# A change to a kernel

A Trainium2 kernel in Tile for eight cores. Each change is traced through the code before it is run; then its result is given, and at the end why.

## The reference

~~~python
import numpy as np
import jax
import jax.numpy as jnp
def _softmax(x, axis=-1):
    return jax.nn.softmax(x, axis=axis)
def _gelu(x):
    return jax.nn.gelu(x, approximate=True)
def _silu(x):
    return jax.nn.silu(x)
def _sigmoid(x):
    return jax.nn.sigmoid(x)
def _layernorm(x, axis=-1, eps=1e-05):
    m = jnp.mean(x, axis=axis, keepdims=True)
    v = jnp.var(x, axis=axis, keepdims=True)
    return (x - m) / jnp.sqrt(v + eps)
def _scatter_add(tgt, idx, src, axis=0):
    return tgt.at[idx].add(src)
def _segment_sum(src, seg, n):
    return jax.ops.segment_sum(src, seg, n)
kernel_name = 'mk_xattn_seq_d1_seqx_r2_07db13'
def setup_float32(seed: int=0):
    np.random.seed(seed)
    _w = jnp.asarray
    def _rec_inputs():
        import jax
        import jax.numpy as jnp
        _rk = jax.random.key(0)
        x = -7.109e-05 + 0.9999 * jax.random.normal(jax.random.fold_in(_rk, 1), (8, 224, 512), jnp.float32)
        _lenS = 224 - jax.random.randint(jax.random.fold_in(_rk, 7), (8,), 0, max(1, 224 // 4) + 1, jnp.int32)
        _lenS2 = 750 - jax.random.randint(jax.random.fold_in(_rk, 8), (8,), 0, max(1, 750 // 4) + 1, jnp.int32)
        _ctx_1024P = jax.random.normal(jax.random.fold_in(_rk, 11), (8, 16, 512), jnp.float32)
        _ctx_1024c = jax.random.dirichlet(jax.random.fold_in(_rk, 511), 0.3 * jnp.ones((16,), jnp.float32), (8, 750))
        _ctx_1024t = jnp.einsum('bsk,bkd->bsd', _ctx_1024c, _ctx_1024P)
        _ctx_1024t = _ctx_1024t * jax.lax.rsqrt(jnp.mean(jnp.square(_ctx_1024t)) + 1e-12) * 0.953939
        ctx_1024 = -5.72187e-05 + 0.999849 * (_ctx_1024t + 0.3 * jax.random.normal(jax.random.fold_in(_rk, 611), (8, 750, 512), jnp.float32))
        return (x, ctx_1024)
    x, ctx_1024 = _rec_inputs()
    def _L0_xattn_setup():
        import jax, jax.numpy as jnp
        import numpy as np
        TOPK = 10
        NUM_HEADS = 16
        key = jax.random.key(0)
        ks = jax.random.split(key, 8)
        B, N, S, D = (32, 1024, 1024, 512)
        sc = 1.0 / np.sqrt(D)
        return {'base_hidden': jax.random.normal(ks[0], (B, N, D), jnp.float32), 'scaffold_hidden': jax.random.normal(ks[1], (B, S, D), jnp.float32), 'in_proj_w': jax.random.normal(ks[2], (3 * D, D), jnp.float32) * sc, 'in_proj_b': jax.random.normal(ks[3], (3 * D,), jnp.float32) * 0.02, 'out_w': jax.random.normal(ks[4], (D, D), jnp.float32) * sc, 'out_b': jax.random.normal(ks[5], (D,), jnp.float32) * 0.02, 'score_w': jax.random.normal(ks[6], (1, D), jnp.float32) * sc, 'score_b': jax.random.normal(ks[7], (1,), jnp.float32) * 0.02}
    _L0_xattn_all = _L0_xattn_setup()
    _L0_xattn_in = {k: v for k, v in _L0_xattn_all.items() if k in ('in_proj_w', 'in_proj_b', 'out_w', 'out_b', 'score_w', 'score_b')}
    del _L0_xattn_all
    return {'x': x, 'ctx_1024': ctx_1024, 'L0_xattn_in_proj_w': _L0_xattn_in['in_proj_w'], 'L0_xattn_in_proj_b': _L0_xattn_in['in_proj_b'], 'L0_xattn_out_w': _L0_xattn_in['out_w'], 'L0_xattn_out_b': _L0_xattn_in['out_b'], 'L0_xattn_score_w': _L0_xattn_in['score_w'], 'L0_xattn_score_b': _L0_xattn_in['score_b']}
def reference_float32(x, ctx_1024, L0_xattn_in_proj_w, L0_xattn_in_proj_b, L0_xattn_out_w, L0_xattn_out_b, L0_xattn_score_w, L0_xattn_score_b):
    import jax
    import jax.numpy as jnp
    def _L0_xattn_ref(base_hidden, scaffold_hidden, in_proj_w, in_proj_b, out_w, out_b, score_w, score_b):
        import jax, jax.numpy as jnp
        import numpy as np
        TOPK = 10
        NUM_HEADS = 16
        B, N, D = base_hidden.shape
        H = NUM_HEADS
        dh = D // H
        scores = jnp.einsum('bnd,d->bn', base_hidden, score_w[0]) + score_b[0]
        _, topk_idx = jax.lax.top_k(scores, TOPK)
        sparse_hidden = jnp.take_along_axis(base_hidden, topk_idx[:, :, None], axis=1)
        Wq, Wk, Wv = jnp.split(in_proj_w, 3, axis=0)
        bq, bk, bv = jnp.split(in_proj_b, 3)
        q = (sparse_hidden @ Wq.T + bq).reshape(B, TOPK, H, dh).transpose(0, 2, 1, 3)
        k = (scaffold_hidden @ Wk.T + bk).reshape(B, -1, H, dh).transpose(0, 2, 1, 3)
        v = (scaffold_hidden @ Wv.T + bv).reshape(B, -1, H, dh).transpose(0, 2, 1, 3)
        scale = 1.0 / np.sqrt(dh).astype(np.float32)
        logits = jnp.einsum('bhqd,bhkd->bhqk', q, k) * scale
        attn = jax.nn.softmax(logits, axis=-1)
        o = jnp.einsum('bhqk,bhkd->bhqd', attn, v).transpose(0, 2, 1, 3).reshape(B, TOPK, D)
        attn_out = o @ out_w.T + out_b
        return base_hidden.at[jnp.arange(B)[:, None], topk_idx].set(attn_out)
    x = _L0_xattn_ref(x, ctx_1024, L0_xattn_in_proj_w, L0_xattn_in_proj_b, L0_xattn_out_w, L0_xattn_out_b, L0_xattn_score_w, L0_xattn_score_b)
    return x
_drawn_inputs = setup_float32
def setup_float32(seed=0):
    import zlib
    import numpy as np
    out = dict(_drawn_inputs(seed))
    spreads = {}
    factors = {'L0_xattn_in_proj_b': 8.0, 'L0_xattn_out_b': 8.0}
    for name, (base, spread) in spreads.items():
        noise = np.random.default_rng([zlib.crc32(name.encode()), seed]).standard_normal(out[name].shape)
        drawn = base * np.exp(spread * noise) if base else spread * noise
        out[name] = jnp.asarray(drawn.astype(out[name].dtype))
    for name, factor in factors.items():
        out[name] = (out[name] * factor).astype(out[name].dtype)
    return out
def setup_inputs():
    return {k: jnp.asarray(v).astype(jnp.bfloat16) for k, v in setup_float32(0).items()}
def reference(**inputs):
    out = reference_float32(**{k: v.astype(jnp.float32) for k, v in inputs.items()})
    return jax.tree.map(lambda v: v.astype(jnp.bfloat16), out)
~~~

## The kernel

This version passes the check below.

~~~python
import numpy as np
import concourse.bass as bass
import concourse.tile as tile
from concourse import mybir
BF = mybir.dt.bfloat16
F32 = mybir.dt.float32
U32 = mybir.dt.uint32
I32 = mybir.dt.int32
ALU = mybir.AluOpType
ACTF = mybir.ActivationFunctionType
AX = mybir.AxisListType
ET = mybir.EngineType
B, N, D, S, H, DH, K = 8, 224, 512, 750, 16, 32, 10
NT = 112
NC, KC = 6, 125
LIMIT = 60.0
def input_shard_spec():
    eight = ("core_a", "core_b", "hbm")
    return {"ctx_1024": (eight, None, None), "L0_xattn_out_w": (("core_a", "core_b"), "hbm")}
def kernel(tc, ins, outs):
    nc = tc.nc
    x, ctx = ins["x"], ins["ctx_1024"]
    w_in, b_in = ins["L0_xattn_in_proj_w"], ins["L0_xattn_in_proj_b"]
    w_out, b_out = ins["L0_xattn_out_w"], ins["L0_xattn_out_b"]
    w_sc = ins["L0_xattn_score_w"]
    out = outs[0]
    outf = out[:, :, :].rearrange("b n d -> (b n) d")
    scale = float(1.0 / np.sqrt(np.float32(DH)))
    v, a, pe, gp, sp = nc.vector, nc.scalar, nc.tensor, nc.gpsimd, nc.sync
    vcopy, acopy = v.tensor_copy, a.copy
    with tc.sbuf_pool(name="sb", bufs=1) as sb, tc.psum_pool(name="ps", bufs=8) as pp, tc.manual_schedule(
        engines={ET.PE, ET.DVE, ET.Activation, ET.SP, ET.Pool}
    ):
        def bank(shape, dt=F32, name="bank"):
            return pp.tile(shape, dt, name=name, tag="bank")
        x_sb = sb.tile([NT, 2, D], BF, name="x_sb")
        wq_sb = sb.tile([128, 256], BF, name="wq_sb")
        wv_sb = sb.tile([128, 256], BF, name="wv_sb")
        wo_sb = sb.tile([128, 256], BF, name="wo_sb")
        wk_sb = sb.tile([128, 4, D], BF, name="wk_sb")
        c_sb = sb.tile([KC, NC, D], BF, name="c_sb")
        ws_row = sb.tile([1, D], BF, name="ws_row")
        bin_row = sb.tile([1, 3 * D], BF, name="bin_row")
        bo_row = sb.tile([1, D], BF, name="bo_row")
        pid = sp.partition_id()
        c_d = ctx[0, :, :].rearrange("(k p) d -> p k d", p=KC)
        a.dma_start(out=c_sb[:, 0:1, :], in_=c_d[:, 0:1, :])
        a.dma_start(out=ws_row[:], in_=w_sc[:, :])
        pid_a = a.partition_id()
        sp.dma_start(out=x_sb[:], in_=x[bass.ds(pid, 1), :, :].rearrange("b (t p) d -> p (b t) d", p=NT))
        a.dma_start(out=wq_sb[:], in_=w_in[bass.ds((pid_a // 2) * 128, 128), bass.ds((pid_a % 2) * 256, 256)])
        wk_d = w_in[D : 2 * D, :].rearrange("(c p) d -> p c d", p=128)
        sp.dma_start(out=bin_row[:], in_=b_in[:].rearrange("(o d) -> o d", o=1))
        sp.dma_start(out=bo_row[:], in_=b_out[:].rearrange("(o d) -> o d", o=1))
        sp.dma_start(out=c_sb[:, 1:3, :], in_=c_d[:, 1:3, :])
        sp.dma_start(out=c_sb[:, 3:6, :], in_=c_d[:, 3:6, :])
        sp.dma_start(out=wk_sb[:, 0:1, :], in_=wk_d[:, 0:1, :])
        zt = sb.tile([128, 512], BF, name="zt")
        v.memset(zt[:], 0.0)
        ident = sb.tile([128, 128], BF, name="ident")
        v.memset(ident[:], 0.0)
        ones = sb.tile([1, 128], BF, name="ones")
        v.memset(ones[:], 1.0)
        onesb = sb.tile([128, 128], BF, name="onesb")
        v.memset(onesb[:], 1.0)
        thr = sb.tile([NT, 2, N], F32, name="thr")
        v.memset(thr[:], -1e-37)
        seg = sb.tile([80, 7], F32, name="seg")
        v.memset(seg[:], float(N))
        hm = sb.tile([128, 4, K], F32, name="hm")
        v.memset(hm[:], 0.0)
        for j in range(4):
            v.memset(hm[32 * j : 32 * j + 32, j, :], scale)
        junk0 = sb.tile([1, 1], BF, name="junk0")
        a.activation(junk0[:], ones[:, 0:1], ACTF.Exp)
        gp.affine_select(out=ident[:], in_=ident[:], compare_op=ALU.not_equal, fill=1.0, base=0,
                         pattern=[[-1, 128]], channel_multiplier=1)
        for t in range(2):
            gp.affine_select(out=thr[:, t, :], in_=thr[:, t, :], compare_op=ALU.is_gt, fill=0.0, base=t * NT,
                             pattern=[[-1, N]], channel_multiplier=1)
        iota10 = sb.tile([NT, K], F32, name="iota10")
        gp.iota(iota10[:], pattern=[[1, K]], base=0, channel_multiplier=0, allow_small_or_imprecise_dtypes=True)
        rowid = sb.tile([NT, 2], BF, name="rowid")
        gp.iota(rowid[:], pattern=[[NT, 2]], base=0, channel_multiplier=1, allow_small_or_imprecise_dtypes=True)
        gp.affine_select(out=seg[:], in_=seg[:], compare_op=ALU.is_ge, fill=0.0, base=-10,
                         pattern=[[-10, 7]], channel_multiplier=1)
        boff = sb.tile([80, 1], F32, name="boff")
        idx_i = sb.tile([80, 1], U32, name="idx_i")
        gate = sb.tile([1, 8], BF, name="gate")
        gate2 = sb.tile([1, 8], BF, name="gate2")
        def dummy(n, width=512):
            wt = bank([128, 512], name="warm")
            for _ in range(n):
                pe.matmul(wt[:, :width], lhsT=zt[:, 0:128], rhs=zt[:, :width], start=True, stop=True)
        def t_group(src, k, r):
            ps = bank([128, 4, 128], BF, name="tps")
            for c in range(4):
                pe.transpose(ps[:, c, :r], src[:r, k, c * 128 : (c + 1) * 128], ident[:r, :r])
            return ps
        cT = sb.tile([128, 4, S + 3], BF, name="cT")
        v.memset(cT[:, :, S : S + 3], 0.0)
        def c_group(k, eng):
            ps = t_group(c_sb, k, KC)
            eng(cT[:, :, k * KC : (k + 1) * KC], ps[:, :, :KC])
        xT = sb.tile([128, 4, N], BF, name="xT")
        wrep = sb.tile([128, 4, 128], BF, name="wrep")
        wq1 = sb.tile([128, 2, 128], BF, name="wq1")
        wvo = sb.tile([128, 2, 2, 128], BF, name="wvo")
        wqT = sb.tile([128, 8, 2, 128], BF, name="wqT")
        w2T = sb.tile([128, 8, 2, 2, 128], BF, name="w2T")
        idx_mine = sb.tile([K, 1], F32, name="idx_mine")
        idx_all = sb.tile([80, 1], F32, name="idx_all")
        rows_all = sb.tile([80, D], BF, name="rows_all")
        mine = sb.tile([K, D], BF, name="mine")
        with tc.collective(replica_groups=[list(range(8))],
                           shared_outs=[idx_all[:], rows_all[:], w2T[:], wqT[:]], sems=4) as cc:
            dummy(4)
            wps = bank([128, 4], name="wps")
            for c in range(4):
                pe.matmul(wps[:, c : c + 1], lhsT=ws_row[:, c * 128 : (c + 1) * 128], rhs=ones[:, 0:1], start=True,
                          stop=True)
            v.tensor_copy(wrep[:], wps[:].unsqueeze(2).to_broadcast([128, 4, 128]))
            c_group(0, acopy)
            dummy(2)
            for c in range(4):
                px = bank([128, N], BF, name="px")
                for t in range(2):
                    pe.transpose(px[:, t * NT : (t + 1) * NT], x_sb[:, t, c * 128 : (c + 1) * 128], ident[:NT, :NT])
                (acopy if c == 2 else vcopy)(xT[:, c, :], px[:])
            pq = bank([128, 2, 128], BF, name="pq")
            for c in range(2):
                pe.transpose(pq[:, c, :], wq_sb[:, c * 128 : (c + 1) * 128], ident[:])
            acopy(wq1[:], pq[:])
            iq = cc.remote_dma_broadcast_einops(wqT[:], wq1[:], remote_sem=cc.sems[3], repeat="R p c f -> S p R c f")
            dummy(1, 128)
            srow = bank([NT, N], name="srow")
            for c in range(4):
                pe.matmul(srow[:], lhsT=wrep[:, c, :NT], rhs=xT[:, c, :], start=(c == 0), stop=(c == 3))
            c_group(1, acopy)
            qps = bank([128, 4, K], name="qps")
            for g in range(4):
                pe.matmul(qps[:, g, :], lhsT=bin_row[:, g * 128 : (g + 1) * 128], rhs=ones[:, :K], start=(g == 0),
                          stop=False)
            bvps = bank([128, 4], name="bvps")
            for g in range(4):
                pe.matmul(bvps[:, g : g + 1], lhsT=bin_row[:, 2 * D + g * 128 : 2 * D + (g + 1) * 128],
                          rhs=ones[:, 0:1], start=True, stop=True)
            gp.memset(wk_sb[0:1, 1, 0:1], 0.0)
            gp.memset(wk_sb[0:1, 2, 0:1], 0.0)
            sp.dma_start(out=wk_sb[:, 1:2, :], in_=wk_d[:, 1:2, :])
            sp.dma_start(out=wk_sb[:, 2:4, :], in_=wk_d[:, 2:4, :])
            sp.dma_start(out=wv_sb[:], in_=w_in[bass.ds((pid // 2) * 128 + 2 * D, 128), bass.ds((pid % 2) * 256, 256)])
            sp.dma_start(out=wo_sb[:], in_=w_out[:, :])
            sp.dma_start(out=out[0:3, :, :], in_=x[0:3, :, :], cond=(pid == 0))
            sval = sb.tile([NT, 2], F32, name="sval")
            rank = sb.tile([NT, 2], F32, name="rank")
            onehot = sb.tile([NT, 2, K], BF, name="onehot")
            for t in range(2):
                junk = sb.tile([NT, NT], F32, name=f"junka{t}")
                v.scalar_tensor_tensor(out=junk[:], in0=srow[:, t * NT : (t + 1) * NT], scalar=1.0,
                                       in1=ident[:NT, :NT], op0=ALU.mult, op1=ALU.mult, accum_out=sval[:, t : t + 1])
            for t in range(2):
                junk = sb.tile([NT, N], F32, name=f"junkb{t}")
                v.scalar_tensor_tensor(out=junk[:], in0=srow[:], scalar=sval[:, t : t + 1], in1=thr[:, t, :],
                                       op0=ALU.subtract, op1=ALU.is_gt, accum_out=rank[:, t : t + 1])
            v.tensor_tensor(out=onehot[:], in0=iota10[:].unsqueeze(1).to_broadcast([NT, 2, K]),
                            in1=rank[:].unsqueeze(2).to_broadcast([NT, 2, K]), op=ALU.is_equal)
            c_group(2, acopy)
            c_group(3, acopy)
            c_group(4, acopy)
            xs_ps = bank([128, 4, K], name="xs_ps")
            for c in range(4):
                for t in range(2):
                    pe.matmul(xs_ps[:, c, :], lhsT=x_sb[:, t, c * 128 : (c + 1) * 128], rhs=onehot[:, t, :],
                              start=(t == 0), stop=(t == 1))
            xsT = sb.tile([128, 4, K], BF, name="xsT")
            vcopy(xsT[:], xs_ps[:])
            ips = bank([K, 1], name="ips")
            for t in range(2):
                pe.matmul(ips[:], lhsT=onehot[:, t, :], rhs=rowid[:, t : t + 1], start=(t == 0), stop=(t == 1))
            vcopy(idx_mine[:], ips[:])
            bvT = sb.tile([128, 4, K], BF, name="bvT")
            v.tensor_copy(bvT[:], bvps[:].unsqueeze(2).to_broadcast([128, 4, K]))
            c_group(5, vcopy)
            cc.wait_inc(cc.sems[3], iq, acquire=[wqT[:]])
            for g in range(4):
                for c in range(4):
                    pe.matmul(qps[:, g, :], lhsT=wqT[:, 2 * g + c // 2, c % 2, :], rhs=xsT[:, c, :],
                              start=False, stop=(g == 3 and c == 3))
            qbd = sb.tile([128, 4, 4, K], BF, name="qbd")
            v.tensor_tensor(out=qbd[:], in0=qps[:].unsqueeze(2).to_broadcast([128, 4, 4, K]),
                            in1=hm[:].unsqueeze(1).to_broadcast([128, 4, 4, K]), op=ALU.mult)
            qk = sb.tile([128, 4, 160], BF, name="qk")
            def keyed(h):
                for i in range(2):
                    kps = bank([128, 2, 80], name="kps")
                    for c in (2 * i, 2 * i + 1):
                        for gg in range(2):
                            g = 2 * h + gg
                            pe.matmul(kps[:, c % 2, gg * 40 : gg * 40 + 40], lhsT=wk_sb[:, g, c * 128 : (c + 1) * 128],
                                      rhs=qbd[:, g, :, :], start=True, stop=True)
                    (vcopy if i == 0 else acopy)(qk[:, 2 * i : 2 * i + 2, h * 80 : h * 80 + 80], kps[:])
            keyed(0)
            i0 = cc.remote_dma_broadcast_einops(idx_all[:], idx_mine[:], remote_sem=cc.sems[0],
                                                repeat="R q f -> S (R q) f")
            cc.wait_inc(cc.sems[0], i0, acquire=[idx_all[:]])
            def logits(h, last):
                t = bank([128, NC, 80], name="Lt")
                for k in range(NC):
                    for c in range(4):
                        pe.matmul(t[:, k, :], lhsT=cT[:, c, k * KC : k * KC + 128],
                                  rhs=qk[:, c, h * 80 : (h + 1) * 80], start=(k == 0 and c == 0),
                                  stop=(last and k == NC - 1 and c == 3))
                return t
            pT = [sb.tile([KC, NC, 80], BF, name=f"pT{h}") for h in range(2)]
            uT = [sb.tile([128, 4, 80], BF, name=f"uT{h}") for h in range(2)]
            rB = [sb.tile([128, 2, 4, K], F32, name=f"rB{h}") for h in range(2)]
            oT = [sb.tile([128, 2, K], BF, name=f"oT{h}") for h in range(2)]
            def attend(h):
                dps = bank([128, 2, 4, K], name="dps")
                for k in range(NC):
                    pe.matmul(dps[:], lhsT=onesb[:KC, :], rhs=pT[h][:, k, :], start=(k == 0), stop=(k == NC - 1))
                v.reciprocal(rB[h][:], dps[:])
                for i in range(2):
                    ups = bank([128, 2, 80], name="ups")
                    for c in (2 * i, 2 * i + 1):
                        for k in range(NC):
                            pe.matmul(ups[:, c % 2, :], lhsT=c_sb[:, k, c * 128 : (c + 1) * 128], rhs=pT[h][:, k, :],
                                      start=(k == 0), stop=(k == NC - 1))
                    acopy(uT[h][:, 2 * i : 2 * i + 2, :], ups[:])
            def heads(h):
                ops = bank([128, 2, 4, K], name="ops")
                for gg in range(2):
                    for c in range(4):
                        pe.matmul(ops[:, gg, :, :], lhsT=w2T[:, 2 * (2 * h + gg) + c // 2, 0, c % 2, :],
                                  rhs=uT[h][:, c, gg * 40 : (gg + 1) * 40], start=(c == 0), stop=(c == 3))
                for j in range(4):
                    q = slice(32 * j, 32 * j + 32)
                    v.tensor_tensor(out=oT[h][q], in0=ops[q, :, j, :], in1=rB[h][q, :, j, :], op=ALU.mult)
            def project():
                fps = [bank([K, 2, 128], name="fps") for _ in range(2)]
                def add(lhs, i, g, stop=False):
                    pe.matmul(fps[i][:], lhsT=lhs, rhs=w2T[:, bass.ds(4 * i + g // 2, 2, step=2), 1, g % 2, :],
                              start=False, stop=stop)
                for i in range(2):
                    pe.matmul(fps[i][:].rearrange("p a b -> p (a b)"), lhsT=ones[:, :K],
                              rhs=bo_row[:, i * 256 : (i + 1) * 256], start=True, stop=False)
                    for g in range(4):
                        add(bvT[:, g, :], i, g)
                heads(1)
                for h in range(2):
                    for i in range(2):
                        for gg in range(2):
                            add(oT[h][:, gg, :], i, 2 * h + gg, stop=(h == 1 and gg == 1))
                for i in range(2):
                    (vcopy if i == 0 else acopy)(mine[:, i * 256 : (i + 1) * 256],
                                                 fps[i][:].rearrange("p a b -> p (a b)"))
            amx = sb.tile([KC, 2], BF, name="amx")
            amax = sb.tile([1, 1], F32, name="amax")
            flag = sb.tile([1, 1], I32, name="flag")
            for h in range(2):
                Lt = logits(h, True)
                a.activation(pT[h][:], Lt[:KC], ACTF.Exp)
                if h == 0:
                    keyed(1)
                    pv = bank([128, 2, 2, 128], BF, name="pv")
                    for i, src in enumerate((wv_sb, wo_sb)):
                        for c in range(2):
                            pe.transpose(pv[:, i, c, :], src[:, c * 128 : (c + 1) * 128], ident[:])
                    acopy(wvo[:], pv[:])
                    i1 = cc.remote_dma_broadcast_einops(w2T[:], wvo[:], remote_sem=cc.sems[1],
                                                        repeat="R p i c f -> S p R i c f")
                    gp.memset(gate[:], 0.0)
                    sp.dma_start(out=gate2[:], in_=gate[:])
                    sp.dma_start(out=out[3:8, :, :], in_=x[3:8, :, :], cond=(pid == 0))
                v.tensor_reduce(out=amx[:, h : h + 1], in_=Lt[:KC].rearrange("p k r -> p (k r)"), axis=AX.X, op=ALU.max,
                                apply_absolute_value=True)
            cc.wait_inc(cc.sems[1], i1, acquire=[w2T[:]])
            attend(0)
            aps = bank([1, 2, 128], BF, name="aps")
            for h in range(2):
                pe.transpose(aps[:, h, :KC], amx[:, h : h + 1], ident[:KC, :KC])
            v.tensor_reduce(out=amax[:], in_=aps[:, :, :KC], axis=AX.XY, op=ALU.max)
            v.tensor_scalar(out=flag[:], in0=amax[:], scalar1=LIMIT, scalar2=None, op0=ALU.is_lt)
            v.tensor_reduce(out=boff[:], in_=seg[:], axis=AX.X, op=ALU.add)
            v.tensor_tensor(out=idx_i[:], in0=idx_all[:], in1=boff[:], op=ALU.add)
            attend(1)
            heads(0)
            project()
            safe = nc.values_load(flag[0:1, 0:1], min_val=0, max_val=1,
                                  skip_runtime_bounds_check_because="a comparison's result")
            with tc.If(safe == 0):
                for h in range(2):
                    mx = sb.tile([KC, 80], BF, name=f"mx{h}")
                    nmx = sb.tile([80, 1], F32, name=f"nmx{h}")
                    dg = sb.tile([80, 80], BF, name=f"dg{h}")
                    Lt = logits(h, True)
                    v.tensor_reduce(out=mx[:], in_=Lt[:KC].rearrange("p k r -> p r k"), axis=AX.X, op=ALU.max)
                    mps = bank([80, KC], BF, name="mps")
                    pe.transpose(mps[:], mx[:], ident[:KC, :KC])
                    v.tensor_reduce(out=nmx[:], in_=mps[:], axis=AX.X, op=ALU.max, negate=True)
                    v.tensor_scalar(out=dg[:], in0=ident[:80, :80], scalar1=nmx[:], scalar2=None, op0=ALU.mult)
                    Lt = logits(h, False)
                    pe.matmul(Lt[:], lhsT=onesb[:80, :], rhs=dg[:].unsqueeze(1).to_broadcast([80, NC, 80]),
                              start=False, stop=True)
                    a.activation(pT[h][:], Lt[:KC], ACTF.Exp)
                    attend(h)
                heads(0)
                project()
            i3 = cc.remote_dma_broadcast_einops(rows_all[:], mine[:], remote_sem=cc.sems[2],
                                                repeat="R q f -> S (R q) f")
            cc.wait_inc(cc.sems[2], i3, acquire=[rows_all[:]])
        gp.indirect_dma_start(out=outf, out_offset=bass.IndirectOffsetOnAxis(ap=idx_i[:, :1], axis=0),
                              in_=rows_all[:], in_offset=None)
~~~

## The check

Each version is built for the chip and then run in the instruction-level simulator with its race detector on. The run must end, and the outputs must be finite and agree with the reference within bounds. A version can fail by a data race, a semaphore race, a deadlock, NaN or inf, wrong values, a read of memory that it has not written, or a refusal by the build. The simulator fills memory that was never written with NaN and refuses most reads of bytes that still belong to an earlier tile. Tile gives a tile its slot at its first write; tiles of one tag take their slots in the order in which the code first writes them, while other ready work may be reordered; a deadlock over slots is found when the kernel is built.

## Change 1, to the kernel above

~~~diff
--- before.py
+++ after.py
@@ -40,8 +40,14 @@
         wk_sb = sb.tile([128, 4, D], BF, name="wk_sb")
         c_sb = sb.tile([KC, NC, D], BF, name="c_sb")
         ws_row = sb.tile([1, D], BF, name="ws_row")
-        bin_row = sb.tile([1, 3 * D], BF, name="bin_row")
-        bo_row = sb.tile([1, D], BF, name="bo_row")
+        b12 = sb.tile([128, 128], BF, name="b12")
+        bo_row = sb.tile([128, D], BF, name="bo_row")
+        zt = sb.tile([128, 512], BF, name="zt")
+        ident = sb.tile([128, 128], BF, name="ident")
+        v.memset(zt[:], 0.0)
+        v.memset(ident[:], 0.0)
+        v.memset(b12[:], 0.0)
+        v.memset(bo_row[:], 0.0)
         pid = sp.partition_id()
         c_d = ctx[0, :, :].rearrange("(k p) d -> p k d", p=KC)
         a.dma_start(out=c_sb[:, 0:1, :], in_=c_d[:, 0:1, :])
@@ -50,19 +56,19 @@
         sp.dma_start(out=x_sb[:], in_=x[bass.ds(pid, 1), :, :].rearrange("b (t p) d -> p (b t) d", p=NT))
         a.dma_start(out=wq_sb[:], in_=w_in[bass.ds((pid_a // 2) * 128, 128), bass.ds((pid_a % 2) * 256, 256)])
         wk_d = w_in[D : 2 * D, :].rearrange("(c p) d -> p c d", p=128)
-        sp.dma_start(out=bin_row[:], in_=b_in[:].rearrange("(o d) -> o d", o=1))
-        sp.dma_start(out=bo_row[:], in_=b_out[:].rearrange("(o d) -> o d", o=1))
-        sp.dma_start(out=c_sb[:, 1:3, :], in_=c_d[:, 1:3, :])
-        sp.dma_start(out=c_sb[:, 3:6, :], in_=c_d[:, 3:6, :])
-        sp.dma_start(out=wk_sb[:, 0:1, :], in_=wk_d[:, 0:1, :])
-        zt = sb.tile([128, 512], BF, name="zt")
-        v.memset(zt[:], 0.0)
-        ident = sb.tile([128, 128], BF, name="ident")
-        v.memset(ident[:], 0.0)
+        sp.dma_start(out=c_sb[:, 1:2, :], in_=c_d[:, 1:2, :])
+        sp.dma_start(out=b12[0:12, :], in_=b_in[:].rearrange("(o d) -> o d", o=12))
+        sp.dma_start(out=c_sb[:, 2:4, :], in_=c_d[:, 2:4, :])
+        sp.dma_start(out=c_sb[:, 4:6, :], in_=c_d[:, 4:6, :])
+        sp.dma_start(out=wk_sb[:, 0:2, :], in_=wk_d[:, 0:2, :])
+        sp.dma_start(out=bo_row[0:1, :], in_=b_out[:].rearrange("(o d) -> o d", o=1))
         ones = sb.tile([1, 128], BF, name="ones")
         v.memset(ones[:], 1.0)
         onesb = sb.tile([128, 128], BF, name="onesb")
         v.memset(onesb[:], 1.0)
+        oT = [sb.tile([128, 2, 128], BF, name=f"oT{h}") for h in range(2)]
+        for h in range(2):
+            v.memset(oT[h][:], 0.0)
         thr = sb.tile([NT, 2, N], F32, name="thr")
         v.memset(thr[:], -1e-37)
         seg = sb.tile([80, 7], F32, name="seg")
@@ -71,10 +77,14 @@
         v.memset(hm[:], 0.0)
         for j in range(4):
             v.memset(hm[32 * j : 32 * j + 32, j, :], scale)
+        sel = sb.tile([128, 12, 40], BF, name="sel")
+        v.memset(sel[:], 0.0)
         junk0 = sb.tile([1, 1], BF, name="junk0")
         a.activation(junk0[:], ones[:, 0:1], ACTF.Exp)
         gp.affine_select(out=ident[:], in_=ident[:], compare_op=ALU.not_equal, fill=1.0, base=0,
                          pattern=[[-1, 128]], channel_multiplier=1)
+        gp.affine_select(out=sel[:], in_=sel[:], compare_op=ALU.not_equal, fill=1.0, base=0,
+                         pattern=[[-1, 12], [0, 40]], channel_multiplier=1)
         for t in range(2):
             gp.affine_select(out=thr[:, t, :], in_=thr[:, t, :], compare_op=ALU.is_gt, fill=0.0, base=t * NT,
                              pattern=[[-1, N]], channel_multiplier=1)
@@ -121,7 +131,8 @@
                           stop=True)
             v.tensor_copy(wrep[:], wps[:].unsqueeze(2).to_broadcast([128, 4, 128]))
             c_group(0, acopy)
-            dummy(2)
+            dummy(1)
+            dummy(1, 160)
             for c in range(4):
                 px = bank([128, N], BF, name="px")
                 for t in range(2):
@@ -138,16 +149,8 @@
                 pe.matmul(srow[:], lhsT=wrep[:, c, :NT], rhs=xT[:, c, :], start=(c == 0), stop=(c == 3))
             c_group(1, acopy)
             qps = bank([128, 4, K], name="qps")
-            for g in range(4):
-                pe.matmul(qps[:, g, :], lhsT=bin_row[:, g * 128 : (g + 1) * 128], rhs=ones[:, :K], start=(g == 0),
-                          stop=False)
-            bvps = bank([128, 4], name="bvps")
-            for g in range(4):
-                pe.matmul(bvps[:, g : g + 1], lhsT=bin_row[:, 2 * D + g * 128 : 2 * D + (g + 1) * 128],
-                          rhs=ones[:, 0:1], start=True, stop=True)
-            gp.memset(wk_sb[0:1, 1, 0:1], 0.0)
+            pe.matmul(qps[:], lhsT=b12[:], rhs=sel[:, 0:4, :K], start=True, stop=False)
             gp.memset(wk_sb[0:1, 2, 0:1], 0.0)
-            sp.dma_start(out=wk_sb[:, 1:2, :], in_=wk_d[:, 1:2, :])
             sp.dma_start(out=wk_sb[:, 2:4, :], in_=wk_d[:, 2:4, :])
             sp.dma_start(out=wv_sb[:], in_=w_in[bass.ds((pid // 2) * 128 + 2 * D, 128), bass.ds((pid % 2) * 256, 256)])
             sp.dma_start(out=wo_sb[:], in_=w_out[:, :])
@@ -179,9 +182,7 @@
             for t in range(2):
                 pe.matmul(ips[:], lhsT=onehot[:, t, :], rhs=rowid[:, t : t + 1], start=(t == 0), stop=(t == 1))
             vcopy(idx_mine[:], ips[:])
-            bvT = sb.tile([128, 4, K], BF, name="bvT")
-            v.tensor_copy(bvT[:], bvps[:].unsqueeze(2).to_broadcast([128, 4, K]))
-            c_group(5, vcopy)
+            c_group(5, acopy)
             cc.wait_inc(cc.sems[3], iq, acquire=[wqT[:]])
             for g in range(4):
                 for c in range(4):
@@ -204,9 +205,11 @@
             i0 = cc.remote_dma_broadcast_einops(idx_all[:], idx_mine[:], remote_sem=cc.sems[0],
                                                 repeat="R q f -> S (R q) f")
             cc.wait_inc(cc.sems[0], i0, acquire=[idx_all[:]])
-            def logits(h, last):
+            def logits(h, last, between=None):
                 t = bank([128, NC, 80], name="Lt")
                 for k in range(NC):
+                    if k == 3 and between is not None:
+                        between()
                     for c in range(4):
                         pe.matmul(t[:, k, :], lhsT=cT[:, c, k * KC : k * KC + 128],
                                   rhs=qk[:, c, h * 80 : (h + 1) * 80], start=(k == 0 and c == 0),
@@ -214,10 +217,9 @@
                 return t
             pT = [sb.tile([KC, NC, 80], BF, name=f"pT{h}") for h in range(2)]
             uT = [sb.tile([128, 4, 80], BF, name=f"uT{h}") for h in range(2)]
-            rB = [sb.tile([128, 2, 4, K], F32, name=f"rB{h}") for h in range(2)]
-            oT = [sb.tile([128, 2, K], BF, name=f"oT{h}") for h in range(2)]
+            rB = [sb.tile([128, 80], F32, name=f"rB{h}") for h in range(2)]
             def attend(h):
-                dps = bank([128, 2, 4, K], name="dps")
+                dps = bank([128, 80], name="dps")
                 for k in range(NC):
                     pe.matmul(dps[:], lhsT=onesb[:KC, :], rhs=pT[h][:, k, :], start=(k == 0), stop=(k == NC - 1))
                 v.reciprocal(rB[h][:], dps[:])
@@ -227,47 +229,50 @@
                         for k in range(NC):
                             pe.matmul(ups[:, c % 2, :], lhsT=c_sb[:, k, c * 128 : (c + 1) * 128], rhs=pT[h][:, k, :],
                                       start=(k == 0), stop=(k == NC - 1))
-                    acopy(uT[h][:, 2 * i : 2 * i + 2, :], ups[:])
+                    v.tensor_tensor(out=uT[h][:, 2 * i : 2 * i + 2, :], in0=ups[:],
+                                    in1=rB[h][:].unsqueeze(1).to_broadcast([128, 2, 80]), op=ALU.mult)
             def heads(h):
-                ops = bank([128, 2, 4, K], name="ops")
+                ops = [bank([128, 4, K], name="ops") for _ in range(2)]
                 for gg in range(2):
-                    for c in range(4):
-                        pe.matmul(ops[:, gg, :, :], lhsT=w2T[:, 2 * (2 * h + gg) + c // 2, 0, c % 2, :],
-                                  rhs=uT[h][:, c, gg * 40 : (gg + 1) * 40], start=(c == 0), stop=(c == 3))
-                for j in range(4):
-                    q = slice(32 * j, 32 * j + 32)
-                    v.tensor_tensor(out=oT[h][q], in0=ops[q, :, j, :], in1=rB[h][q, :, j, :], op=ALU.mult)
+                    pe.matmul(ops[gg][:], lhsT=b12[:], rhs=sel[:, 8 + 2 * h + gg, :], start=True, stop=False)
+                for i in range(2):
+                    for gg in range(2):
+                        for c in (2 * i, 2 * i + 1):
+                            pe.matmul(ops[gg][:], lhsT=w2T[:, 2 * (2 * h + gg) + i, 0, c % 2, :],
+                                      rhs=uT[h][:, c, gg * 40 : (gg + 1) * 40], start=False, stop=(c == 3))
+                for gg in range(2):
+                    for j in range(4):
+                        q = slice(32 * j, 32 * j + 32)
+                        (vcopy if gg == 0 else acopy)(oT[h][q, gg, :K], ops[gg][q, j, :])
             def project():
-                fps = [bank([K, 2, 128], name="fps") for _ in range(2)]
-                def add(lhs, i, g, stop=False):
-                    pe.matmul(fps[i][:], lhsT=lhs, rhs=w2T[:, bass.ds(4 * i + g // 2, 2, step=2), 1, g % 2, :],
-                              start=False, stop=stop)
-                for i in range(2):
-                    pe.matmul(fps[i][:].rearrange("p a b -> p (a b)"), lhsT=ones[:, :K],
+                fps = [bank([128, 2, 128], name="fps") for _ in range(2)]
+                for i in range(2):
+                    pe.matmul(fps[i][:].rearrange("p a b -> p (a b)"), lhsT=onesb[:],
                               rhs=bo_row[:, i * 256 : (i + 1) * 256], start=True, stop=False)
-                    for g in range(4):
-                        add(bvT[:, g, :], i, g)
                 heads(1)
                 for h in range(2):
                     for i in range(2):
                         for gg in range(2):
-                            add(oT[h][:, gg, :], i, 2 * h + gg, stop=(h == 1 and gg == 1))
+                            pe.matmul(fps[i][:], lhsT=oT[h][:, gg, :],
+                                      rhs=w2T[:, bass.ds(4 * i + h, 2, step=2), 1, gg, :],
+                                      start=False, stop=(h == 1 and gg == 1))
                 for i in range(2):
                     (vcopy if i == 0 else acopy)(mine[:, i * 256 : (i + 1) * 256],
-                                                 fps[i][:].rearrange("p a b -> p (a b)"))
+                                                 fps[i][:K].rearrange("p a b -> p (a b)"))
             amx = sb.tile([KC, 2], BF, name="amx")
             amax = sb.tile([1, 1], F32, name="amax")
             flag = sb.tile([1, 1], I32, name="flag")
+            def pieces():
+                pv = bank([128, 2, 2, 128], BF, name="pv")
+                for i, src in enumerate((wv_sb, wo_sb)):
+                    for c in range(2):
+                        pe.transpose(pv[:, i, c, :], src[:, c * 128 : (c + 1) * 128], ident[:])
+                acopy(wvo[:], pv[:])
             for h in range(2):
-                Lt = logits(h, True)
+                Lt = logits(h, True, pieces if h == 0 else None)
                 a.activation(pT[h][:], Lt[:KC], ACTF.Exp)
                 if h == 0:
                     keyed(1)
-                    pv = bank([128, 2, 2, 128], BF, name="pv")
-                    for i, src in enumerate((wv_sb, wo_sb)):
-                        for c in range(2):
-                            pe.transpose(pv[:, i, c, :], src[:, c * 128 : (c + 1) * 128], ident[:])
-                    acopy(wvo[:], pv[:])
                     i1 = cc.remote_dma_broadcast_einops(w2T[:], wvo[:], remote_sem=cc.sems[1],
                                                         repeat="R p i c f -> S p R i c f")
                     gp.memset(gate[:], 0.0)
@@ -282,9 +287,9 @@
                 pe.transpose(aps[:, h, :KC], amx[:, h : h + 1], ident[:KC, :KC])
             v.tensor_reduce(out=amax[:], in_=aps[:, :, :KC], axis=AX.XY, op=ALU.max)
             v.tensor_scalar(out=flag[:], in0=amax[:], scalar1=LIMIT, scalar2=None, op0=ALU.is_lt)
+            attend(1)
             v.tensor_reduce(out=boff[:], in_=seg[:], axis=AX.X, op=ALU.add)
             v.tensor_tensor(out=idx_i[:], in0=idx_all[:], in1=boff[:], op=ALU.add)
-            attend(1)
             heads(0)
             project()
             safe = nc.values_load(flag[0:1, 0:1], min_val=0, max_val=1,
~~~

### Trace

**Step 1. Hunks in order.**
- Inputs: `bin_row` [1,1536] becomes `b12` [128,128]; `bo_row` grows to 128 partitions. Both are zeroed on DVE; `zt` and `ident` move up.
- SP DMAs: `b12[0:12]` and `bo_row[0:1]` are loaded; `c_sb` is split 1:2, 2:4, 4:6; `wk_sb` is loaded 0:2. `oT` [128,2,128] is allocated early and zeroed.
- `sel` [128,12,40] is zeroed, then patterned by GpSimd.
- `dummy(2)` becomes two dummies, one 160 wide.
- The `qps` bias is one matmul; `bvps` and its bank go; the gate memset and reload of `wk_sb` chunk 1 go.
- `bvT` goes; `c_group(5)` moves to ACT.
- `logits` gains a callback at k == 3.
- `rB` and `dps` become [128,80]; `uT` is scaled by `rB`.
- `heads` uses two banks, adds the bias, copies on DVE and ACT.
- `project` uses 128-row `fps` and drops the `bvT` terms.
- `pv` work moves into `pieces`. The `boff`/`idx_i` work moves after `attend(1)`.

**Step 2. Who writes `b12` and `bo_row`?** `v.memset(b12[:], 0.0)` covers 128 partitions, then `sp.dma_start(out=b12[0:12, :], ...)` overwrites twelve rows. 1536 / 12 = 128, so row o holds b_in[128o : 128o+128]. The memset and the DMA overlap through one tile, a tracked write-after-write. `bo_row[0:1, :]` follows the same shape with 512 elements. The full-height matmul operands therefore have every byte written, and rows 12..127 are zero rather than NaN.

**Step 3. What does `sel` contain?** The selector's affine value is p - g, with pattern `[[-1, 12], [0, 40]]`. For `not_equal`, the zero input stays where p != g and 1.0 is filled where p == g, which is the form that makes `ident`. Trip g = 0 fills partition 0, g = 5 partition 5, g = 11 partition 11; the zero step repeats it over 40 columns. The memset reaches all 128 × 480 elements first. The Trainium skill does not say whether a zero step is refused in this instruction; the printed pattern is an ordinary generator with coefficient 0, so a small doubt remains.

**Step 4. Is the query bias still right?** `pe.matmul(qps[:], lhsT=b12[:], rhs=sel[:, 0:4, :K], start=True, stop=False)` gives out[m,g,q] = b12[g,m] = b_in[128g + m]. Old code put the same value there, with ones over K columns. Both free shapes are 4 × 10. The start covers all forty columns and sets their bits, so the later `start=False` matmuls on `qps[:, g, :]` add for g = 0, 1, 2 and 3. The last, g = 3 and c = 3, stops. This agrees with PSUM accumulation as the Trainium skill's PSUM page states it: first_mm clears the bank's bits and overwrites, and matmuls without it add where a bit is set.

**Step 5. Weight chunks.** Chunk 1 of `wk_sb` now arrives in the 0:2 DMA. A surviving `gp.memset(wk_sb[0:1, 1, 0:1])` would have wiped an element; the diff deletes it. The memset of chunk 2 precedes the 2:4 DMA, which rewrites that byte. `keyed(0)` reads g = 0,1 and `keyed(1)` reads g = 2,3, all loaded. The context DMAs cover 0, 1, 2..3, 4..5 without a gap.

**Step 6. Normalisation moved to `uT`.** `dps` is `onesb` times `pT`, so every partition holds all eighty denominators. The column order is gg*40 + j*10 + q, as in `qk`. The multiply takes `ups` [128,2,80] from PSUM and `rB` broadcast from SBUF: one PSUM input, legal. For i = 0 it writes chunks 0:2, for i = 1 chunks 2:4. Since the denominator does not depend on c, scaling before Wv equals scaling after it. With logits below 60, exp stays near 1e26 and its reciprocal near 1e-26, both within fp32. Finite.

**Step 7. Value bias and `heads`.** For h = 0, gg = 0 the selector row is 8, holding b_in[1024:1152]; for h = 1, gg = 1 it is 11, the last value block. The bias is added once, after normalisation; since attention weights sum to one, that equals the reference. Old code projected it separately through `bvT`, and those terms are gone, so it is not counted twice. Index `2 * (2 * h + gg) + i` equals the old one with c // 2 = i. The two interleaved groups might clear each other's bits: each `ops[gg]` is its own tile, hence its own bank, and only the bias matmul has start. The rhs is [128,40] against output [128,4,10], the pairing that the old `uT` matmul also used, forty elements each.

**Step 8. Copies out.** DVE reads `ops[0]`, ACT reads `ops[1]`: different banks, so no collision. Slices start at 0, 32, 64, 96. Outputs go to `oT[h][q, gg, :K]`, disjoint by gg; columns 10..127 keep the early zeros. The 128-column `lhsT` thus reads written data everywhere.

**Step 9. `project`.** `onesb` [128,128] against zero-padded `bo_row` sums to row 0, the bias, on all 128 outputs. With g = 2h+gg, g // 2 = h and g % 2 = gg, so `bass.ds(4 * i + h, 2, step=2)` matches the old slice. The final copy takes `fps[i][:K]`, ten rows into `mine` [10,512]. The shape agrees.

**Step 10. Can the eight slots lock up?** Before the `tc.If`, first writes run: warm, wps, tps, warm, warm, four px, pq, warm, srow, tps, qps, three tps, xs_ps, ips, tps, two kps, Lt, pv, two kps, Lt, dps, two ups, aps, dps, two ups, two ops, two fps, two ops. Under a strict rotation of eight, the last tps follows srow (position 11 to 19), whose DVE readers come earlier; the second `keyed(0)` bank follows qps (13 to 21), read by `qbd` before it. At the tail two fps and two pairs of ops make six, all released by copies that need no later bank. `pv` opens inside `Lt`, but its ACT copy comes before the Exp that waits on `Lt`, so ACT does not wait on itself. PE needs `wv_sb` and `wo_sb`, issued earlier on SP. No cycle.

**Step 11. Callback and moved lines.** At k = 3 four transposes write another bank; `Lt`'s bits are untouched, and its k = 3..5 matmuls continue without start. `wvo` is complete before broadcast `i1`, which keeps its place and wait. `idx_i` is still written before the final scatter. In the fallback, `logits(h, True)` takes `between=None`. The added SBUF is a few KiB per partition against a small total.

**Step 12. Weighing.** No fault was found. The riskiest new access is the full 128-row read of `b12` and `bo_row` and the 128-column read of `oT`, closed by `v.memset(b12[:], 0.0)`, `v.memset(bo_row[:], 0.0)` and `v.memset(oT[h][:], 0.0)`. What remains is a build rule on the zero-step pattern or on an operand shape. The forecast is that the version passes.

Verdict before the run: it passes the check (chance of passing: 86 in 100).

### Result

The version passed the check.

## Why change 1 passed

A near version gave wrong values:

~~~text
AssertionError: relative error 3.574024e-02 > 2e-2
assert 0.03574024181139023 < 0.02
~~~

From that version to this one (the hunks that bear on the fault; 3 others are left out):

~~~diff
--- before.py
+++ after.py
@@ -41,7 +41,12 @@
         c_sb = sb.tile([KC, NC, D], BF, name="c_sb")
         ws_row = sb.tile([1, D], BF, name="ws_row")
-        bin_row = sb.tile([128, 3 * D], BF, name="bin_row")
+        b12 = sb.tile([128, 128], BF, name="b12")
         bo_row = sb.tile([128, D], BF, name="bo_row")
-        gp.memset(bin_row[:], 0.0)
+        zt = sb.tile([128, 512], BF, name="zt")
+        ident = sb.tile([128, 128], BF, name="ident")
+        v.memset(zt[:], 0.0)
+        v.memset(ident[:], 0.0)
+        v.memset(b12[:], 0.0)
+        v.memset(bo_row[:], 0.0)
         pid = sp.partition_id()
         c_d = ctx[0, :, :].rearrange("(k p) d -> p k d", p=KC)
@@ -53,13 +58,9 @@
         wk_d = w_in[D : 2 * D, :].rearrange("(c p) d -> p c d", p=128)
         sp.dma_start(out=c_sb[:, 1:2, :], in_=c_d[:, 1:2, :])
-        sp.dma_start(out=bin_row[0:1, :], in_=b_in[:].rearrange("(o d) -> o d", o=1))
+        sp.dma_start(out=b12[0:12, :], in_=b_in[:].rearrange("(o d) -> o d", o=12))
         sp.dma_start(out=c_sb[:, 2:4, :], in_=c_d[:, 2:4, :])
         sp.dma_start(out=c_sb[:, 4:6, :], in_=c_d[:, 4:6, :])
         sp.dma_start(out=wk_sb[:, 0:2, :], in_=wk_d[:, 0:2, :])
         sp.dma_start(out=bo_row[0:1, :], in_=b_out[:].rearrange("(o d) -> o d", o=1))
-        zt = sb.tile([128, 512], BF, name="zt")
-        v.memset(zt[:], 0.0)
-        ident = sb.tile([128, 128], BF, name="ident")
-        v.memset(ident[:], 0.0)
         ones = sb.tile([1, 128], BF, name="ones")
         v.memset(ones[:], 1.0)
@@ -67,5 +68,4 @@
         v.memset(onesb[:], 1.0)
         oT = [sb.tile([128, 2, 128], BF, name=f"oT{h}") for h in range(2)]
-        v.memset(bo_row[:], 0.0)
         for h in range(2):
             v.memset(oT[h][:], 0.0)
~~~

The place that could most easily have broken is the output bias. `project()` multiplies `onesb[:]` by `bo_row`, so row 0 must hold the bias and rows 1 to 127 zero. Tile keeps two overlapping writes of one tile in the order in which the code gives them, so the later write stands. In the passing version `v.memset(bo_row[:], 0.0)` comes before `sp.dma_start(out=bo_row[0:1, :], ...)`, and the load has the last word on row 0.

The near version has that memset after the DMA, beside the `oT` memsets, and it covers row 0 too. Every byte is written and ordered, so no NaN and no race follows: the bias is simply added as zero. The message `relative error 3.574024e-02 > 2e-2` fits. The bias is drawn at 0.02 and multiplied by 8.0, about 0.16, and it is missing from 10 of 224 rows; 0.16 times the square root of 10/224 is about 0.034, for values near 1. The message does not name the tile, but this size agrees.

Its `bin_row` had the safe order (`gp.memset` first, then the load), so the move to `b12` is likely not what repaired the values; neither half was run alone. The rule comes from the code and Tile's tracking of write-after-write.

On a chip. No chip run of this version is shown, and a pass in the simulator leaves that open.

The trace in hindsight. Step 2 decided it: it read `b12`'s memset before its DMA and gave `bo_row` "the same shape". Step 12 credited the memsets with closing unwritten bytes, which is true, but the near version shows that their place before the load is what keeps the bias.

Step 11 is false: "The added SBUF is a few KiB per partition". Per partition, `bin_row` 3072 bytes and `bvT` 80 go; `b12` 256, `sel` 960 and twice 472 for `oT` come; `bo_row` and `rB` keep their size. Before padding the total falls by 992 bytes.

The positions in step 10 hold when counted from zero. Its clause "all released by copies that need no later bank" is false for `fps`: both are first written before `heads(1)`, and their copies into `mine` wait for `oT[1]`, which comes from the two `ops` banks first written after them. No cycle follows, because those six banks fit in the eight slots. Step 3's doubt over the zero step in `pattern=[[-1, 12], [0, 40]]` is settled by the pass, for the build and simulator only.

To carry over. When a one-row operand is widened to 128 partitions with a zero fill, check that the fill stands before the load of the real row in the code; a fill after it erases the data in an ordered, finite way that only the value comparison shows.
